# Causal attention with rotary positions and a top-8 mixture of experts

A Trainium2 kernel in raw Bass, and a series of changes to it. Each change is traced through the code, then its result is given.

The kernel normalises 1024 tokens, projects them to queries, keys, values and router logits, runs causal attention for 16 heads in four groups, and adds a top-8-of-64 expert layer. Each group has 12 steps: the tensor engine writes scores into the banks of `B_BANKS`, the scalar engine turns them into `probs` with `exps`, and `pv` accumulates the values in PSUM, from where `att_out` copies them to `att_raw`. The row maxima, transposes and output projections of the attention are "attention units" that rotate through `A_BANKS` and are drained by the vector engine. The experts run between groups 1 and 2, and their gathered results are added to `x_sb` rank by rank. Every engine has its own instruction stream, and hand-placed semaphores such as `s_bp`, `s_be`, `s_pv`, `s_acc`, `s_ap` and `s_ad` order them.

## The inputs

The reference program's inputs, by name, type and shape:

~~~text
L0_attn_x: float32 [1, 1024, 256]
L0_attn_wq: float32 [256, 256]
L0_attn_wk: float32 [256, 256]
L0_attn_wv: float32 [256, 256]
L0_attn_wo: float32 [256, 256]
L0_ffn_gate_weight: float32 [64, 256]
L0_ffn_w_gate: float32 [64, 256, 96]
L0_ffn_w_up: float32 [64, 256, 96]
L0_ffn_w_down: float32 [64, 96, 256]
~~~

## The kernel

This version passes the check below. Parts that the changes do not touch are left out, as marked.

~~~python
from contextlib import ExitStack
import concourse.bass as bass
from concourse import mybir
F32 = mybir.dt.float32
F32R = mybir.dt.float32r
BF16 = mybir.dt.bfloat16
I32 = mybir.dt.int32
U32 = mybir.dt.uint32
ALU = mybir.AluOpType
ACT = mybir.ActivationFunctionType
AX = mybir.AxisListType
P = 128
N = 1024
D = 256
NT = N // P
DC = D // P
H = 16
DK = D // H
HG = 4
G = H // HG
VW = 32
VC = 20
E = 64
K = 8
I = 96
W_ROW = DC * 2 * I
EXTRA = 32
EXTRA_BITS = 5
CAP = P + EXTRA
EG = 4
NG = E // EG
XR = 272
ID, SLOT_AT = D, D + K
XROWS = N * K + 2 * P
SPILL_UNITS = 2 * P
TURN = 21
SPILL_TURNS = 3
BIG = float(1 << 20)
SLOT_BASE = float(1 << 14)
GBUFS = 4
MASKED = -1.0e30
TAKEN = -3.0e38
EPS = 1e-5
LN_BATCHES = (0, 2, 5, NT)
BOUNDED = "the table is made of experts clamped to E - 1"
B_BANKS, PV_BANK, A_BANKS = (0, 1, 2), 3, (5, 6, 7)
RING, GU_BANKS, EXTRA_BANK = (0, 1, 2), (5, 3), 7
HALF = N // 2
CT = NT // 2
SLOTS = 3
STEPS = [(0, kt) for kt in reversed(range(CT))] + [(1, kt) for kt in reversed(range(NT))]
NS = len(STEPS)
MAXIMA_AT = ((-1, NS, 68), (0, CT, 176), (0, NS, 296), (1, NS, 464), (2, NS, 576))
SUMS_FROM = 16
OUT_START, LAST_OUT = 14, 36
NEG_LAG = 2
STAGE_DMAS = 5
BEFORE_EXPERTS = 2
def a_units(i):
    if i < CT:
        low, width = [], (i + 1) * P
    else:
        low, width = [((j,), 0, HALF, False) for j in range(HG)], (i + 1 - CT) * P
    heads = min(HG, HALF // width)
    return low + [(tuple(range(j, j + heads)), HALF if i >= CT else 0, width, True) for j in range(0, HG, heads)]
def queries(step):
    half, kt = STEPS[step]
    return max(kt * P, half * HALF), (half + 1) * HALF
def attention_order():
    stream = []
    for g in range(G):
        tiles = list(reversed(range(CT))) + list(reversed(range(CT, NT)))
        for n, i in enumerate(tiles):
            units = a_units(i)
            for u, (heads, _, width, _) in enumerate(units):
                stream.append((len(heads) * width // P, [("max", g, i, u)]))
                if u == min(NEG_LAG, len(units) - 1) and n == CT:
                    stream.append((0, [("neg", g, 0)]))
                if u == min(NEG_LAG, len(units) - 1) and n == 0 and g > 0:
                    stream.append((0, [("neg", g - 1, 1)]))
        if g == G - 1:
# ... lines 82 to 85 left out
    for g in range(-1, G + 1):
        for step in range(NS):
            for j in range(HG):
                here = at[(g, step, j)] = []
                if (step, j) == (7, HG - 1) and 0 <= g < G:
                    here += [("post", g, 0)]
                if (step, j) == (3, HG - 1) and g >= 1:
                    here += [("post", g - 1, 1)]
                if (g, step, j) == (1, 5, 3):
# ... lines 95 to 103 left out
                for (at_0, units_0), (at_1, units_1) in zip([((-1, 0), 0)] + marks, marks):
                    if at_0 < now <= at_1 or (at_0[1] == NS and (at_0[0] + 1, 0) < now <= at_1):
                        first = at_0[1] if at_0[0] == at_1[0] else 0
                        span = sum(weight[first:at_1[1]]) * HG
                        done = sum(weight[first:step]) * HG + weight[step] * (j + 1)
                        share = units_0 + (units_1 - units_0) * done // span
                        break
                while stream and (taken < share or stream[0][0] == 0):
                    work, units = stream.pop(0)
                    taken += work
                    here += units
    return at
def ring_order():
    order = [("x", 0, 0), ("x", 0, 1)]
    for n in range(NG):
        for p in range(2):
            order += [("x", n + 1, p)] if n + 1 < NG else []
            order += [("y", n, p)]
    return order
def build(nc, x, cos, sin, w_in, w_out, w_gu, w_down, out):
    ctx = ExitStack()
    with ctx:
        def sb(name, shape, dt=F32):
            return ctx.enter_context(nc.sbuf_tensor(name, shape, dt))
        def sem(name):
            return ctx.enter_context(nc.semaphore(name))
        def dram(name, shape, dt=F32):
            return nc.dram_tensor(name, shape, dt).ap()
        WIN = 3 * D + E
        LUMP = 2 * P
# ... lines 134 to 142 left out
        ident_b = sb("ident_b", [P, P], BF16)
        ones_b = sb("ones_b", [P, P], BF16)
        zero_b = sb("zero_b", [P, P], BF16)
        before_b = sb("before_b", [P, P], BF16)
        base_b = sb("base_b", [P, P], BF16)
        mask_kq = sb("mask_kq", [P, P], BF16)
        fill_b = sb("fill_b", [P, 512], BF16)
        zero = sb("zero", [P, 512])
        part = sb("part", [P, 1])
# ... lines 152 to 155 left out
        minus_half = sb("minus_half", [P, NT])
        v_aug = sb("v_aug", [P, NT, H, VC])
        mx = sb("mx", [P, 2, 2, HG, CT])
        mx_low = sb("mx_low", [P, 2, HG, CT])
        neg_hi = sb("neg_hi", [HG * CT, 2, 2, P], F32R)
        neg_lo = sb("neg_lo", [HG * CT, 2, 2, P], F32R)
        att_raw = sb("att_raw", [P, N])
        rec = sb("rec", [P, 4, HG])
        att = sb("att", [P, NT, D])
# ... lines 165 to 201 left out
        def front_sb(name, shape, dt=F32):
            return front.enter_context(nc.sbuf_tensor(name, shape, dt))
# ... lines 204 to 226 left out
        slot1 = [second.enter_context(nc.sbuf_tensor(name, [P, 2, HG, HALF], F32R)) for name in ("qz1", "kz1")]
# ... lines 228 to 236 left out
        def hidden_part(n):
            return work[0:I, h_at + n * h_size:h_at + (n + 1) * h_size].rearrange("p (e n) -> p e n", e=2)
# ... lines 239 to 244 left out
        part_hi = third.enter_context(nc.sbuf_tensor("part_hi", [P, 2, 4, LUMP], F32R))
        part_lo = third.enter_context(nc.sbuf_tensor("part_lo", [P, 2, 4, LUMP], F32R))
# ... lines 247 to 250 left out
        ps = ctx.enter_context(nc.psum_tensor("ps", [P, 8, 512], F32))
# ... lines 252 to 346 left out
        CONSTS = 11
        SPILL_LOADS = 16 * 3 * EG
        CLEARS = (4, 4, 2)
# ... lines 350 to 358 left out
        def a_bank(unit):
            return ps[:, A_BANKS[a_no[unit] % len(A_BANKS)], :]
        def b_no(g, step, j):
            return (g * NS + step) * HG + j
        def head_rows(tile, g, j, tile_no, rows_):
            c, t = divmod(tile_no, CT)
            return tile[g % SLOTS][0:rows_, c, j, t * P:(t + 1) * P]
        def ring_bank(kind, n, p):
            return ps[:, RING[ring_no[(kind, n, p)] % len(RING)], :]
        def wait_ring(eng, kind, n, p):
            turn = ring_no[(kind, n, p)] - len(RING)
            if turn >= 0:
                was, m, q = ring[turn]
                eng.wait_ge(s_Xe[q], m + 1) if was == "x" else eng.wait_ge(s_ye, 2 * m + q + 1)
        def gate_up_banks(p):
            return ps[0:I, GU_BANKS[p]:GU_BANKS[p] + 2, :]
        def token_half(tile, c, row=64):
            return tile[row:P, c, :, :].rearrange("p h n -> p (h n)")
        def loop_groups(eng, more, body):
            with eng.Fori(1, SPILL_TURNS + 1) as turn:
                with eng.If(turn <= more):
                    with eng.Fori(0, TURN) as u:
                        body(turn * TURN + u + (1 - TURN))
        def load_more(eng):
            return eng.value_load(steps_i[0:1, 0:1], min_val=0, max_val=SPILL_TURNS)
# ... lines 384 to 394 left out
            def store_parts(m):
                for w, (tile, ready) in enumerate(((part_hi, s_hi), (part_lo, s_lo))):
                    sp.wait_ge(ready, 2 * m + 2)
                    sp.dma_start(qk_parts[:, w, :].rearrange("(b p) n -> p b n", p=P)[:, :, m * LUMP:(m + 1) * LUMP],
                                 tile[:, m % 2, :, :].bitcast(F32)).then_inc(s_parts[m % 2], 16)
# ... lines 400 to 412 left out
            def place_negmax(g, c):
                sp.wait_ge(s_neg, neg_order.index((g, c)) + 1)
                for r, src in ((96, neg_hi), (97, neg_lo)):
                    sp.dma_start(qz[g % SLOTS][r:r + 1, c, :, :].bitcast(F32).rearrange("o h (i q) -> o (h i) q", q=P),
                                 src[:, g % 2, c, :].bitcast(F32)).then_inc(s_negd[g % SLOTS][c], 16)
# ... lines 418 to 428 left out
            def load_gate_up(n):
                sp.dma_start(wgu[n % 2], w_gu[n].rearrange("p e w -> p (e w)")).then_inc(s_wg[n % 2], 16)
            def load_down(n):
                sp.dma_start(wdn[n % 2][0:I, :], w_down[n].rearrange("i e d -> i (e d)")).then_inc(s_wd[n % 2], 16)
            def registers(table, top):
                _, v = nc.values_load_multi_w_load_instructions(
                    table, engines=[mybir.EngineType.SP], min_val=0, max_val=top,
                    skip_runtime_bounds_check_because=BOUNDED)
                return v
            def load_rows(n):
                b = n % 2
                at = registers(first_i[0:1, n * EG:(n + 1) * EG], N * K)
                for e in range(EG):
                    sp.dma_start(xe[b][:, e, :], xd[bass.ds(at[e], P), :]).then_inc(s_xm[b], 16)
                for e in range(EG):
                    sp.dma_start(xe[b][e * EXTRA:(e + 1) * EXTRA, EG, :],
                                 xd[bass.ds(at[e] + P, EXTRA), :]).then_inc(s_xx[b], 16)
# ... lines 446 to 501 left out
            def spill_group(s):
                sp.wait_ge(s_ssc, s * 16)
                sp.dma_start(drop_now[:, :], drop_spill[:, bass.ds(s, 1), :].rearrange("p s a -> p (s a)")).then_inc(s_spill, 16)
                load_spill(s)
# ... lines 506 to 526 left out
        def _(pool):
            chained = [0]
            def link(ins):
                chained[0] += 1
                ins.then_inc(s_pchain, 1)
                pool.wait_ge(s_pchain, chained[0])
# ... lines 533 to 537 left out
            def spare_keys(b, w):
                pool.memset(token_half(kz[b], w, 0).bitcast(F32), 1.0).then_inc(s_clear[b], 1)
            spare_keys(0, 0)
            for n, (lo, hi) in enumerate(zip(LN_BATCHES, LN_BATCHES[1:])):
                pool.wait_ge(s_var, hi)
                pool.tensor_tensor(rstd[:, lo:hi], var_eps[:, lo:hi], minus_half[:, lo:hi], ALU.pow).then_inc(s_rstd, 1)
                if n == 0:
                    spare_keys(0, 1)
                    pool.memset(ones[:, :], 1.0).then_inc(s_ones, 1)
            def constants(n):
                if n == 0:
                    link(pool.memset(ident_b[:, :], 0.0))
                    pool.affine_select(out=ident_b[:, :], in_=ident_b[:, :], compare_op=ALU.not_equal, fill=1.0, base=0,
                                       pattern=[[-1, P]], channel_multiplier=1).then_inc(s_const, 1)
                    pool.memset(ones_b[:, :], 1.0).then_inc(s_const, 1)
                    pool.memset(zero_b[:, :], 0.0).then_inc(s_const, 1)
                if n == 0:
                    pool.memset(chosen_before[:, 0, :], 0.0).then_inc(s_before, 1)
                if n == 1:
                    link(pool.memset(base_b[:, :], 0.0))
# ... lines 558 to 566 left out
                if n == 3:
                    pool.memset(fill_b[:, :], 0.0).then_inc(s_const, 1)
                if n == 4:
                    pool.iota(part[:, :], [[0, 1]], base=0, channel_multiplier=1,
                              allow_small_or_imprecise_dtypes=True).then_inc(s_const, 1)
                    pool.iota(part_i[:, 0:1], [[0, 1]], base=0, channel_multiplier=1).then_inc(s_const, 1)
                    pool.iota(unit_at[:, :], [[EXTRA, SPILL_UNITS]], base=0, channel_multiplier=0,
                              allow_small_or_imprecise_dtypes=True).then_inc(s_const, 1)
                if n == 6:
                    link(pool.memset(rows[:, :, D:XR], 0.0))
                    pool.iota(rows[:, :, ID], [[P * K, NT]], base=0, channel_multiplier=K,
                              allow_small_or_imprecise_dtypes=True).then_inc(s_pad, 1)
                if n == 5 and VC > DK + 1:
                    link(pool.memset(v_aug[:, :, :, DK + 1:VC], 0.0))
                if n == 5:
                    pool.memset(v_aug[:, :, :, DK:DK + 1], 1.0).then_inc(s_const, 1)
            def add_choices(t):
                pool.wait_ge(s_chosen, t)
                pool.wait_ge(s_before, t)
                pool.tensor_tensor(chosen_before[:, t, :], chosen_before[:, t - 1, :], chosen[:, t - 1, :],
                                   ALU.add).then_inc(s_before, 1)
            for t in range(NT):
# ... lines 589 to 607 left out
            def scatter(source, at, signal):
                pool.indirect_dma_start(yd[:, :], bass.IndirectOffsetOnAxis(ap=at, axis=0), source, None,
                                        bounds_check=N * K - 1, oob_is_err=False).then_inc(signal, 16)
            for n in range(NG):
                b = n % 2
# ... lines 613 to 619 left out
            def spill_group(s):
                pool.wait_ge(s_sye, s + 1)
                pool.sem_inc(s_sbeg, 1)
                scatter(yx_sb[0], dst[:, 0, EG:EG + 1], s_ssc)
# ... lines 624 to 628 left out
        def _(act):
            act.dma_start(cos_sb[:, :, :], cos).then_inc(s_rope_tab, 16)
            act.dma_start(sin_sb[:, :, :], sin).then_inc(s_rope_tab, 16)
            act.wait_ge(s_zero, 1)
            def zeros(lo, hi, n):
                return zero[lo:hi, :].rearrange("p (a n) -> p a n", a=1).to_broadcast([hi - lo, n, 512])
            act.dma_start(xd[N * K:XROWS, :].rearrange("(a p) d -> p a d", p=P),
                          zero[:, 0:XR].rearrange("p (a n) -> p a n", a=1).to_broadcast([P, 2, XR])).then_inc(s_filled, 16)
            def spare_queries(b, w):
                act.activation(token_half(qz[b], w).rearrange("p (a n) -> p a n", n=512), zeros(64, P, HG),
                               ACT.Copy).then_inc(s_clear[b], 1)
            spare_queries(0, 0)
            spare_queries(0, 1)
            def xT_out(t):
                act.wait_ge(s_xT, t + 1)
                act.activation(xnT[:, :, t * P:(t + 1) * P],
                               ps[:, t % 2, 0:DC * P].rearrange("p (c n) -> p c n", n=P), ACT.Copy).then_inc(s_xTe, 1)
            def v_out(t):
                act.wait_ge(s_projv, t + 1)
                bank = ps[:, 4 + t % 2, :]
                act.activation(logits[:, t, :], bank[:, D:D + E], ACT.Copy)
                act.activation(v_aug[:, t, :, 0:DK], bank[:, 0:D].rearrange("p (h c) -> p h c", c=DK),
                               ACT.Copy).then_inc(s_vlog, 1)
            def hi_out(t):
                m = t // 2
                act.wait_ge(s_qkT, t + 1)
                if m >= 2:
                    act.wait_ge(s_parts[m % 2], 32 * (m // 2))
                act.activation(part_hi[:, m % 2, :, t % 2 * P:(t % 2 + 1) * P],
                               ps[:, 6 + t % 2, :].rearrange("p (b n) -> p b n", n=P), ACT.Copy).then_inc(s_hi, 1)
            xT_out(0)
            for t in range(NT):
# ... lines 661 to 669 left out
                act.wait_ge(s_parts[b], 64)
            for w in range(2):
                act.activation(token_half(qz[2], w).rearrange("p (a n) -> p a n", n=512), zeros(64, P, HG), ACT.Copy)
                act.activation(token_half(kz[2], w).rearrange("p (a n) -> p a n", n=512), zeros(64, P, HG),
                               ACT.Copy, bias=1.0).then_inc(s_clear[2], 1)
            def exps(g, step, j):
                if (g, step) > (0, 1):
                    act.wait_ge(s_pv, g * NS + step - 1)
                lo, hi = queries(step)
                n = b_no(g, step, j)
                act.wait_ge(s_bp, n + 1)
                act.activation(probs[:, step % 2, j, lo % HALF:HALF],
                               ps[:, B_BANKS[n % len(B_BANKS)], lo % HALF:HALF],
                               ACT.Exp, scale=DK ** -0.5).then_inc(s_be, 1)
            def att_out(g, q):
                act.wait_ge(s_pv, g * NS + (CT, NS)[q])
                if g >= 1:
                    act.wait_ge(s_ap, a_no[("post", g - 1, q)] + 1)
                act.activation(att_raw[:, q * HALF:(q + 1) * HALF], ps[:, PV_BANK + q, :], ACT.Copy).then_inc(s_acc, 1)
            def tanh(n, p, width):
                act.wait_ge(s_gu, n * 2 + p + 1)
                act.activation(th[p][:, :, 0:width], gate_up_banks(p)[:, :, 0:width], ACT.Tanh,
                               scale=0.5).then_inc(s_th, 1)
            def xT_pair(n):
                act.wait_ge(s_X, n * 2 + 1)
                if n >= 2:
                    act.wait_ge(s_gu, 2 * n - 3)
                act.activation(xT[n % 2][:, 0:2, :, 0:P],
                               ring_bank("x", n, 0).rearrange("p (e c n) -> p e c n", e=2, c=DC),
                               ACT.Copy).then_inc(s_Xe[0], 1)
            def result(n, p):
                b = n % 2
                act.wait_ge(s_dn, n * 2 + p + 1)
                if p == 0 and n >= 2:
                    act.wait_ge(s_ysc[b], 16 * (EG + 1) * (n // 2))
                bank = ring_bank("y", n, p)
                for e in range(2):
                    i = 2 * p + e
                    last = act.activation(y_sb[b][:, i * D:(i + 1) * D], bank[:, e * D:(e + 1) * D], ACT.Copy)
                last.then_inc(s_ye, 1)
            def spare_result(n):
                act.wait_ge(s_dnx, n + 1)
                act.activation(yx_sb[n % 2], ps[:, EXTRA_BANK, D:2 * D], ACT.Copy).then_inc(s_yxe, 1)
            def spill_group(s):
                act.wait_ge(s_sgu, s + 1)
# ... lines 715 to 720 left out
                else:
                    act.wait_ge(s_ssc, s * 16)
                act.activation(yx_sb[0], ps[:, EXTRA_BANK, D:2 * D], ACT.Copy).then_inc(s_sye, 1)
            def experts():
                xT_pair(0)
# ... lines 726 to 729 left out
                    tanh(n, 0, CAP)
                    tanh(n, 1, CAP)
                    if n + 1 < NG:
                        xT_pair(n + 1)
                    result(n, 0)
                    result(n, 1)
                    spare_result(n)
                spill_group(0)
                act.wait_ge(s_table, 2)
                more = load_more(act)
                loop_groups(act, more, spill_group)
            for g in range(G):
                if g == BEFORE_EXPERTS:
                    att_out(g - 1, 1)
                    experts()
                for step in range(NS):
                    for j in range(HG):
                        exps(g, step, j)
                    if step == 1 and g > 0 and g != BEFORE_EXPERTS:
                        att_out(g - 1, 1)
                    if step == CT + 1:
                        att_out(g, 0)
            att_out(G - 1, 1)
            act.wait_ge(s_aT, 1)
            act.activation(attT[:, HALF:N], ps[:, 0, :], ACT.Copy).then_inc(s_aTe, 1)
        @block.tensor
        def _(pe):
            def x_transpose(t):
                pe.wait_ge(s_xn, t + 1)
                if t >= 2:
                    pe.wait_ge(s_xTe, t - 1)
                for c in range(DC):
                    last = pe.transpose(ps[:, t % 2, c * P:(c + 1) * P], rows[:, t, c * P:(c + 1) * P], ident[:, :])
                last.then_inc(s_xT, 1)
            def project(t):
                pe.wait_ge(s_xTe, t + 1)
                if t >= 2:
                    pe.wait_ge(s_rope, 3 * (t - 1))
                for c in range(DC):
                    last = pe.matmul(ps[:, 2 + t % 2, 0:2 * D], xnT[:, c, t * P:(t + 1) * P],
                                     w_in_sb[:, c, 0:2 * D], start=(c == 0), stop=(c == DC - 1))
                last.then_inc(s_proj, 1)
            def project_v(t):
                if t >= 2:
                    pe.wait_ge(s_vlog, t - 1)
                for c in range(DC):
                    last = pe.matmul(ps[:, 4 + t % 2, 0:WIN - 2 * D], xnT[:, c, t * P:(t + 1) * P],
                                     w_in_sb[:, c, 2 * D:WIN], start=(c == 0), stop=(c == DC - 1))
                last.then_inc(s_projv, 1)
            def qk_transpose(t):
                pe.wait_ge(s_rot, t + 1)
                if t >= 2:
                    pe.wait_ge(s_lo, t - 1)
                for b in range(4):
                    last = pe.transpose(ps[:, 6 + t % 2, b * P:(b + 1) * P], qk_rot[:, t % 2, b * P:(b + 1) * P],
                                        ident[:, :])
                last.then_inc(s_qkT, 1)
            pe.wait_ge(s_ident, 1)
            x_transpose(0)
            pe.wait_ge(s_wqk, 16)
            for t in range(NT):
                if t + 1 < NT:
                    x_transpose(t + 1)
                project(t)
                if t == 0:
                    pe.wait_ge(s_wload, 32)
                if t >= 1:
                    qk_transpose(t - 1)
                project_v(t)
            qk_transpose(NT - 1)
            pe.wait_ge(s_const, CONSTS)
            def counts():
                pe.wait_ge(s_chosen, NT)
                pe.wait_ge(s_before, NT)
                everywhere = chosen[:, :, :].rearrange("p t e -> p (t e)")
                pe.matmul(ps[:, 3, 0:E], ones_b[:, :], chosen_before[:, NT - 1, :], start=True, stop=False)
                pe.matmul(ps[:, 3, 0:E], ones_b[:, :], chosen[:, NT - 1, :], start=False, stop=True)
                pe.matmul(ps[:, 4, :], before_b[:, :], everywhere, start=True, stop=False)
                pe.matmul(ps[:, 4, :], base_b[:, :], everywhere, start=False, stop=False)
                pe.matmul(ps[:, 4, :], ones_b[:, :], chosen_before[:, :, :].rearrange("p t e -> p (t e)"),
                          start=False, stop=True).then_inc(s_cnt, 1)
            counts()
            pe.wait_ge(s_lo, NT)
            def a_free(unit):
                n = a_no[unit]
                if n >= len(A_BANKS):
                    pe.wait_ge(s_ad, n - len(A_BANKS) + 1)
                return a_bank(unit)
            def max_scores(g, i, u):
                heads, lo, width, diagonal = a_units(i)[u]
                if u == 0:
                    for c in range(1 if i < CT else 2):
                        pe.wait_ge(s_staged[g % SLOTS][c], 16 * STAGE_DMAS * (g // SLOTS + 1))
                    pe.wait_ge(s_clear[g % SLOTS], CLEARS[g % SLOTS])
                bank = a_free(("max", g, i, u))
                for n, j in enumerate(heads):
                    last = pe.matmul(bank[:, n * width:(n + 1) * width], head_rows(qz, g, j, i, 96),
                                     kz[g % SLOTS][0:96, lo // HALF, j, 0:width], start=True, stop=True,
                                     skip_group_check=True)
                    if diagonal:
                        last = pe.matmul(bank[:, (n + 1) * width - P:(n + 1) * width], mask_kq[:, :], ident_b[:, :],
                                         start=False, stop=True, skip_group_check=True)
                last.then_inc(s_ap, 1)
            def neg_transpose(g, c):
                bank = a_free(("neg", g, c))
                if c == 1:
                    pe.wait_ge(s_mx, g + 1)
                else:
                    pe.wait_ge(s_ad, a_no[("max", g, 0, 0)] + 1)
                pe.transpose(bank[0:HG * CT, 0:P], mx[:, g % 2, c, :, :].rearrange("p h i -> p (h i)"),
                             ident[:, :]).then_inc(s_ap, 1)
            def scores(g, step, j):
                half, kt = STEPS[step]
                lo, hi = queries(step)
                n = b_no(g, step, j)
                if n >= len(B_BANKS):
                    pe.wait_ge(s_be, n - len(B_BANKS) + 1)
                a = lo % HALF
                bank = ps[:, B_BANKS[n % len(B_BANKS)], :]
                last = pe.matmul(bank[:, a:HALF], head_rows(kz, g, j, kt, P), qz[g % SLOTS][:, half, j, a:HALF],
                                 start=True, stop=True, skip_group_check=True)
                if lo == kt * P:
                    last = pe.matmul(bank[:, a:a + P], ident_b[:, :], mask_kq[:, :], start=False, stop=True,
                                     skip_group_check=True)
                last.then_inc(s_bp, 1)
            def pv(g, step):
                half, kt = STEPS[step]
                lo, hi = queries(step)
                pe.wait_ge(s_be, b_no(g, step, HG - 1) + 1)
                if step in (0, CT):
                    if g >= 1:
                        pe.wait_ge(s_acc, 2 * (g - 1) + half + 1)
                    pe.matmul(ps[:, PV_BANK + half, :], zero_b[:, :], fill_b[:, :], start=True, stop=True)
                for j in range(HG):
                    last = pe.matmul(ps[VW * j:VW * j + VC, PV_BANK + half, lo % HALF:HALF],
                                     v_aug[:, kt, g * HG + j, :], probs[:, step % 2, j, lo % HALF:HALF],
                                     start=False, stop=True, skip_group_check=True)
                last.then_inc(s_pv, 1)
            def post(g, q):
                bank = a_free(("post", g, q))
                pe.wait_ge(s_acc, 2 * g + q + 1)
                for t in range(4):
                    last = pe.transpose(bank[:, t * P:(t + 1) * P], att_raw[:, (4 * q + t) * P:(4 * q + t + 1) * P],
                                        ident[:, :])
                last.then_inc(s_ap, 1)
            def spread_columns(q):
                bank = a_free(("table", q))
                pe.wait_ge(s_ones, 1)
                pe.wait_ge(s_spread, 1)
                lo, hi = ((0, 2 * SPILL_UNITS), (2 * SPILL_UNITS, 3 * SPILL_UNITS))[q]
                pe.matmul(bank[:, 0:hi - lo], ones[:, :], spread[:, lo:hi], start=True, stop=True).then_inc(s_ap, 1)
            def att_transpose(c, t):
                bank = a_free(("att", c, t))
                pe.wait_ge(s_att, (4, 2 * G - 1)[c])
                pe.transpose(bank[:, 0:P], att[:, t, c * P:(c + 1) * P], ident[:, :]).then_inc(s_ap, 1)
            def out_part(c, t):
                bank = a_free(("out", c, t))
                pe.wait_ge(s_ad, a_no[("att", c, t)] + 1)
                pe.matmul(bank[:, 0:D], (attT_first, attT)[c][:, t * P:(t + 1) * P], w_out_sb[:, c, :],
                          start=True, stop=True).then_inc(s_ap, 1)
            def transpose_pair(n, p):
                if p == 0:
# ... lines 892 to 923 left out
            def down(n, p):
                pe.wait_ge(s_h, n * 2 + p + 1)
                wait_ring(pe, "y", n, p)
                bank = ring_bank("y", n, p)
                for e in range(2):
                    last = pe.matmul(bank[:, e * D:(e + 1) * D], hh[p][:, e, 0:P],
                                     wdn[n % 2][0:I, (2 * p + e) * D:(2 * p + e + 1) * D], start=True, stop=True)
                last.then_inc(s_dn, 1)
            def spare_down(n):
                pe.wait_ge(s_Xxe, min(n + 2, NG))
                for e in range(EG):
                    last = pe.matmul(ps[EXTRA * e:EXTRA * (e + 1), EXTRA_BANK, D:2 * D], hh[e // 2][:, e % 2, P:CAP],
                                     wdn[n % 2][0:I, e * D:(e + 1) * D], start=True, stop=True, skip_group_check=True)
                last.then_inc(s_dnx, 1)
            def spill_group(s):
# ... lines 939 to 949 left out
                for e in range(EG):
                    for w in range(2):
                        at_bank = (2 * e + w) * EXTRA
                        for c in range(DC):
                            at = e * W_ROW + (2 * c + w) * I
                            last = pe.matmul(ps[0:I, GU_BANKS[0], at_bank:at_bank + EXTRA], wgu[0][:, at:at + I],
                                             xT[0][:, e, c, P:CAP], start=(c == 0), stop=(c == DC - 1),
                                             skip_group_check=True)
                last.then_inc(s_sgu, 1)
                pe.wait_ge(s_sh, s + 1)
                for e in range(EG):
                    last = pe.matmul(ps[EXTRA * e:EXTRA * (e + 1), EXTRA_BANK, D:2 * D], spill_h[:, e, :],
                                     wdn[0][0:I, e * D:(e + 1) * D], start=True, stop=True, skip_group_check=True)
                last.then_inc(s_sdn, 1)
            def experts():
# ... lines 965 to 967 left out
                transpose_spare(0)
                pe.wait_ge(s_acc, 2 * BEFORE_EXPERTS)
                for n in range(NG):
                    gate_up(n, 0)
# ... lines 972 to 989 left out
            for g in range(-1, G + 1):
                if g == BEFORE_EXPERTS:
                    pv(g - 1, NS - 1)
                    experts()
                for step in range(NS):
                    half, kt = STEPS[step]
                    if step in (0, CT) and 0 <= g < G:
                        pe.wait_ge(s_negd[g % SLOTS][half], 32 * (g // SLOTS + 1))
                    if step == 0 and g == 0:
                        pe.wait_ge(s_smap, 1)
                    for j in range(HG):
                        if 0 <= g < G:
                            scores(g, step, j)
                        for kind, *what in a_at[(g, step, j)]:
                            make[kind](*what)
                        if j == 1 and 0 <= g < G and step >= 1:
                            pv(g, step - 1)
                        if j == 1 and g >= 1 and g != BEFORE_EXPERTS and step == 0:
                            pv(g - 1, NS - 1)
            pe.wait_ge(s_att, 2 * G)
# ... lines 1010 to 1013 left out
            for m in range(CT // 2):
                for t in (2 * m, 2 * m + 1):
                    last = pe.matmul(ps[:, 1 + m, t % 2 * D:(t % 2 + 1) * D], attT[:, (CT + t) * P:(CT + t + 1) * P],
                                     w_out_sb[:, 1, :], start=True, stop=True)
                last.then_inc(s_op, 1)
        @block.vector
        def _(dve):
            chained = [0]
            def link(ins):
                chained[0] += 1
                ins.then_inc(s_vchain, 1)
                dve.wait_ge(s_vchain, chained[0])
            def measure(t):
                dve.wait_ge(s_x[t], 16)
                link(dve.bn_stats(stats[:, t, :], x_sb[:, t, :]))
                link(dve.bn_aggr(moments[:, t, :], stats[:, t, :]))
                dve.tensor_scalar(var_eps[:, t:t + 1], moments[:, t, 1:2], EPS, None, ALU.add).then_inc(s_var, 1)
            def normalise(t):
                dve.wait_ge(s_rstd, sum(t >= border for border in LN_BATCHES))
                dve.tensor_scalar(rows[:, t, 0:D], x_sb[:, t, :], moments[:, t, 0:1], rstd[:, t:t + 1],
                                  ALU.subtract, ALU.mult).then_inc(s_xn, 1)
# ... lines 1035 to 1040 left out
                def table(tab):
                    return tab[:, t, :].rearrange("p (a c) -> p a c", a=1).to_broadcast([P, heads, DK])
# ... lines 1043 to 1055 left out
            def top(t):
                dve.wait_ge(s_vlog, t + 1)
                dve.max(top_v[:, t, :], logits[:, t, :]).then_inc(s_top, 1)
            def replace(t):
                dve.wait_ge(s_top, t + 1)
                dve.match_replace(slot_map[:, t, :], top_v[:, t, :], logits[:, t, :], TAKEN).then_inc(s_rep, 1)
            def choose(t):
                dve.wait_ge(s_rep, t + 1)
                dve.tensor_tensor(chosen[:, t, :], slot_map[:, t, :], logits[:, t, :], ALU.not_equal).then_inc(s_chosen, 1)
# ... lines 1065 to 1074 left out
                    normalise(t + LN_BATCHES[1] + 1)
                if t >= 2:
                    choose(t - 2)
                if t >= 1:
                    top(t - 1)
                    lo_out(t - 1)
                    replace(t - 1)
            top(NT - 1)
            choose(NT - 2)
            replace(NT - 1)
            choose(NT - 1)
            lo_out(NT - 1)
            def by_expert(vector):
                return vector[:, :].rearrange("p (a e) -> p a e", a=1).to_broadcast([P, NT, E])
            dve.wait_ge(s_const, CONSTS)
            def count_and_map():
                dve.wait_ge(s_cnt, 1)
                dve.wait_ge(s_ones, 1)
                counted = ps[:, 4, :].rearrange("p (t e) -> p t e", e=E)
                link(dve.tensor_copy(cnt[:, :], ps[:, 3, 0:E]))
                link(dve.tensor_tensor_scan(c_end[:, :], ones[:, 0:E], cnt[:, :], 0.0, ALU.mult, ALU.add))
                link(dve.scalar_tensor_tensor(first_row[:, :], c_end[:, :], 1.0, cnt[:, :], ALU.add, ALU.subtract))
                link(dve.tensor_tensor(slot_map[:, :, :], counted, by_expert(first_row), ALU.add))
                dve.sem_inc(s_smap, 1)
                dve.wait_ge(s_pad, 1)
                for t in range(NT):
                    dve.max(slot_f[:, t, :], slot_map[:, t, :]).then_inc(s_slotf, 1)
                    dve.max(rows[:, t, SLOT_AT:SLOT_AT + K], slot_map[:, t, :]).then_inc(s_row, 1)
                    dve.wait_ge(s_slotf, t + 1)
                    dve.tensor_scalar(slot_i[:, t, :], slot_f[:, t, :], -1.0 - SLOT_BASE, None, ALU.add).then_inc(s_sloti, 1)
            count_and_map()
            def differences():
                dve.tensor_tensor(logits[:, :, :], logits[:, :, :], top_v[:, :, 0:1].to_broadcast([P, NT, E]),
                                  ALU.subtract).then_inc(s_d, 1)
            def weights():
                dve.wait_ge(s_e, 1)
                link(dve.tensor_tensor(logits[:, :, :], logits[:, :, :], chosen[:, :, :], ALU.mult))
                link(dve.tensor_reduce(top_s[:, :], logits[:, :, :], AX.X, ALU.add))
                link(dve.reciprocal(top_r[:, :], top_s[:, :]))
# ... lines 1114 to 1186 left out
            def use_max(g, i, u):
# ... lines 1188 to 1193 left out
                dve.tensor_reduce(best, bank, AX.X, ALU.max).then_inc(s_ad, 1)
                if i == CT and u == len(a_units(i)) - 1:
                    dve.wait_ge(s_ad, a_no[unit] + 1)
                    dve.tensor_tensor(mx[:, g % 2, 1, :, :], mx[:, g % 2, 1, :, :], mx_low[:, g % 2, :, :],
# ... lines 1198 to 1209 left out
            def use_post(g, q):
                unit = ("post", g, q)
                dve.wait_ge(s_ap, a_no[unit] + 1)
                bank = a_bank(unit).rearrange("p (t h c) -> p t h c", h=HG, c=VW)
                link(dve.reciprocal(rec[:, :, :].rearrange("p t (h a) -> p t h a", a=1), bank[:, :, :, DK:DK + 1]))
                dve.tensor_tensor(
# ... lines 1216 to 1220 left out
                dve.sem_inc(s_ad, 1)
            summed, projected = [0], {}
            def use_att(c, t):
                unit = ("att", c, t)
                if (c, t) == (0, 0):
                    dve.wait_ge(s_scat, 16 * NT * K)
                dve.wait_ge(s_ap, a_no[unit] + 1)
                dve.tensor_copy((attT_first, attT)[c][:, t * P:(t + 1) * P], a_bank(unit)[:, 0:P]).then_inc(s_ad, 1)
            def use_out(c, t):
                unit = ("out", c, t)
                dve.wait_ge(s_ap, a_no[unit] + 1)
                if summed[0]:
                    dve.wait_ge(s_rsum, summed[0])
                projected[t] = a_no[unit] + 1
                dve.tensor_tensor(x_sb[:, t, :], a_bank(unit)[:, 0:D], x_sb[:, t, :], ALU.add).then_inc(s_ad, 1)
# ... lines 1236 to 1245 left out
            def xT_pair(n):
                dve.wait_ge(s_X, n * 2 + 2)
                if n >= 2:
                    dve.wait_ge(s_gu, 2 * n - 2)
                dve.tensor_copy(xT[n % 2][:, 2:4, :, 0:P], ring_bank("x", n, 1)
                                .rearrange("p (e c n) -> p e c n", e=2, c=DC)).then_inc(s_Xe[1], 1)
            def xT_spare(n):
                dve.wait_ge(s_Xx, n + 1)
                if n >= 2:
                    dve.wait_ge(s_gu, 2 * n - 2)
                dve.tensor_copy(xT[n % 2][:, :, :, P:CAP].rearrange("p e c n -> p c e n"),
                                ps[:, EXTRA_BANK, 0:D].rearrange("p (c e n) -> p c e n", c=DC, e=EG)).then_inc(s_Xxe, 1)
# ... lines 1258 to 1309 left out
                        weights()
                    if 3 <= n < 3 + K:
                        weights_of_rank(n - 3, 0)
                        weights_of_rank(n - 3, 1)
                spill_group(0)
                dve.wait_ge(s_table, 2)
                more = load_more(dve)
                loop_groups(dve, more, spill_group)
            def sum_rank(t, k):
                if k == 0:
                    dve.wait_ge(s_g[t % GBUFS], 16 * (t // GBUFS + 1))
                if summed[0]:
                    dve.wait_ge(s_rsum, summed[0])
                if t in projected:
                    dve.wait_ge(s_ad, projected[t])
                last = dve.scalar_tensor_tensor(x_sb[:, t, :], gathered[t % GBUFS][:, k, :], w_rank[:, t, k:k + 1],
                                                x_sb[:, t, :], ALU.mult, ALU.add)
                last.then_inc(s_rsum, 1)
                summed[0] += 1
                if k == K - 1:
                    dve.wait_ge(s_rsum, summed[0])
                    dve.sem_inc(s_sum, 1)
                    dve.sem_inc(s_comb, 1)
            prepare = {(0, 5): drops, (0, 9): spill_counts, (1, 2): spill_units}
            use = {"att": use_att, "out": use_out, "table": tables, "max": use_max, "neg": use_neg, "post": use_post}
            for g in range(-1, G + 1):
                if g == BEFORE_EXPERTS:
                    experts()
                for step in range(NS):
                    for j in range(HG):
                        for kind, *what in a_at[(g, step, j)]:
                            use[kind](*what)
                        turn = ((g - BEFORE_EXPERTS) * NS + step) * HG + j - SUMS_FROM
                        if 0 <= turn < NT * K:
                            sum_rank(turn // K, turn % K)
                    if (g, step) in prepare:
                        prepare[(g, step)]()
            dve.wait_ge(s_ad, len(a_order))
            for m in range(CT // 2):
# ... lines 1349 to 1351 left out
def kernel(**inputs):
# ... lines 1353 to 1359 left out
    sin = np.repeat(np.sin(ang), 2, axis=1).astype(f32) * np.tile(np.array([-1, 1], f32), DK // 2)
    def by_tile(a):
        return np.ascontiguousarray(a.reshape(NT, P, DK).transpose(1, 0, 2))
# ... lines 1363 to 1371 left out
    arrays = {k: np.ascontiguousarray(v) for k, v in arrays.items()}
    nc = bacc.Bacc("TRN2", target_bir_lowering=False, num_devices=1)
    args = [nc.dram_tensor(k, v.shape, mybir.dt.from_np(v.dtype), kind="ExternalInput").ap() for k, v in arrays.items()]
    out = nc.dram_tensor("out", (N, D), F32, kind="ExternalOutput").ap()
# ... lines 1376 to 1379 left out
~~~

## The check

Each version is built for the chip and then run in the instruction-level simulator with its race detector on. The run must end, and the outputs must be finite and agree with the reference within bounds. A version can fail by a data race (a PSUM bank conflict among them), a semaphore race, a deadlock, NaN or inf, wrong values, a read of memory that it has not written, or a refusal by the build. The simulator fills memory that was never written with NaN and refuses most reads of bytes that still belong to an earlier tile.

## Change 1, to the kernel above

~~~diff
--- before.py
+++ after.py
@@ -685,7 +685,7 @@
                 act.wait_ge(s_pv, g * NS + (CT, NS)[q])
                 if g >= 1:
                     act.wait_ge(s_ap, a_no[("post", g - 1, q)] + 1)
-                act.activation(att_raw[:, q * HALF:(q + 1) * HALF], ps[:, PV_BANK + q, :], ACT.Copy).then_inc(s_acc, 1)
+                act.activation(att_raw[:, q * HALF:(q + 1) * HALF], ps[:, PV_BANK, :], ACT.Copy).then_inc(s_acc, 1)
             def tanh(n, p, width):
                 act.wait_ge(s_gu, n * 2 + p + 1)
                 act.activation(th[p][:, :, 0:width], gate_up_banks(p)[:, :, 0:width], ACT.Tanh,
@@ -745,9 +745,9 @@
                 for step in range(NS):
                     for j in range(HG):
                         exps(g, step, j)
-                    if step == 1 and g > 0 and g != BEFORE_EXPERTS:
+                    if step == 0 and g > 0 and g != BEFORE_EXPERTS:
                         att_out(g - 1, 1)
-                    if step == CT + 1:
+                    if step == CT:
                         att_out(g, 0)
             att_out(G - 1, 1)
             act.wait_ge(s_aT, 1)
@@ -804,9 +804,9 @@
                 everywhere = chosen[:, :, :].rearrange("p t e -> p (t e)")
                 pe.matmul(ps[:, 3, 0:E], ones_b[:, :], chosen_before[:, NT - 1, :], start=True, stop=False)
                 pe.matmul(ps[:, 3, 0:E], ones_b[:, :], chosen[:, NT - 1, :], start=False, stop=True)
-                pe.matmul(ps[:, 4, :], before_b[:, :], everywhere, start=True, stop=False)
-                pe.matmul(ps[:, 4, :], base_b[:, :], everywhere, start=False, stop=False)
-                pe.matmul(ps[:, 4, :], ones_b[:, :], chosen_before[:, :, :].rearrange("p t e -> p (t e)"),
+                pe.matmul(ps[:, B_BANKS[1], :], before_b[:, :], everywhere, start=True, stop=False)
+                pe.matmul(ps[:, B_BANKS[1], :], base_b[:, :], everywhere, start=False, stop=False)
+                pe.matmul(ps[:, B_BANKS[1], :], ones_b[:, :], chosen_before[:, :, :].rearrange("p t e -> p (t e)"),
                           start=False, stop=True).then_inc(s_cnt, 1)
             counts()
             pe.wait_ge(s_lo, NT)
@@ -857,11 +857,11 @@
                 lo, hi = queries(step)
                 pe.wait_ge(s_be, b_no(g, step, HG - 1) + 1)
                 if step in (0, CT):
-                    if g >= 1:
-                        pe.wait_ge(s_acc, 2 * (g - 1) + half + 1)
-                    pe.matmul(ps[:, PV_BANK + half, :], zero_b[:, :], fill_b[:, :], start=True, stop=True)
+                    if g >= 1 or half == 1:
+                        pe.wait_ge(s_acc, 2 * g + half)
+                    pe.matmul(ps[:, PV_BANK, :], zero_b[:, :], fill_b[:, :], start=True, stop=True)
                 for j in range(HG):
-                    last = pe.matmul(ps[VW * j:VW * j + VC, PV_BANK + half, lo % HALF:HALF],
+                    last = pe.matmul(ps[VW * j:VW * j + VC, PV_BANK, lo % HALF:HALF],
                                      v_aug[:, kt, g * HG + j, :], probs[:, step % 2, j, lo % HALF:HALF],
                                      start=False, stop=True, skip_group_check=True)
                 last.then_inc(s_pv, 1)
@@ -1090,7 +1090,7 @@
             def count_and_map():
                 dve.wait_ge(s_cnt, 1)
                 dve.wait_ge(s_ones, 1)
-                counted = ps[:, 4, :].rearrange("p (t e) -> p t e", e=E)
+                counted = ps[:, B_BANKS[1], :].rearrange("p (t e) -> p t e", e=E)
                 link(dve.tensor_copy(cnt[:, :], ps[:, 3, 0:E]))
                 link(dve.tensor_tensor_scan(c_end[:, :], ones[:, 0:E], cnt[:, :], 0.0, ALU.mult, ALU.add))
                 link(dve.scalar_tensor_tensor(first_row[:, :], c_end[:, :], 1.0, cnt[:, :], ALU.add, ALU.subtract))
~~~

The change accumulates both query halves in `PV_BANK`, moves each in-loop `att_out` one step earlier, adjusts the `s_acc` waits in `pv`, and moves one `counts` sum to `B_BANKS[1]`. Two things are to be checked: whether each `att_out` that a clearing `pv` awaits through `s_acc` needs no `scores` queued behind that `pv`, and whether `count_and_map` finishes reading `B_BANKS[1]` before `scores` writes it.

`pv(g, CT)` clears bank 3 once `s_acc` reaches 2g + 1, the increment of `att_out(g, 0)`. That copy stands after `exps(g, 4, 3)` and waits for `s_pv` at 12g + 4, which `pv(g, 3)` supplies. The tensor queue holds `scores(g, 4, 1)`, `pv(g, 3)`, `scores(g, 4, 2)` to `scores(g, 5, 1)`, then `pv(g, 4)`, so all of step 4's scores are ahead of the clear. For g of 1 or more, `pv(g, 0)` awaits 2g, from `att_out(g - 1, 1)`. That copy needs step 0's scores and `pv(g - 1, NS - 1)`, while `pv(g, 0)` is queued behind `scores(g, 1, 1)`. For g = 2 both the last `pv` and its copy precede `experts()`. No awaited copy needs a score behind the waiting `pv`.

`scores` first writes `B_BANKS[1]` at n = 1, in group 0. Ahead of it stands `pe.wait_ge(s_smap, 1)`. The vector engine raises `s_smap` after `link` has awaited the `slot_map` addition, which reads `counted`. Units of the pass g = -1 write banks 5, 6 and 7, so the sums survive until they are read.

Verdict: it passes the check.

Result: the version passed the check.

## Change 2, to the kernel above

~~~diff
--- before.py
+++ after.py
@@ -1325,9 +1325,8 @@
                 last = dve.scalar_tensor_tensor(x_sb[:, t, :], gathered[t % GBUFS][:, k, :], w_rank[:, t, k:k + 1],
                                                 x_sb[:, t, :], ALU.mult, ALU.add)
                 last.then_inc(s_rsum, 1)
-                summed[0] += 1
                 if k == K - 1:
-                    dve.wait_ge(s_rsum, summed[0])
+                    dve.wait_ge(s_rsum, t * K + K)
                     dve.sem_inc(s_sum, 1)
                     dve.sem_inc(s_comb, 1)
             prepare = {(0, 5): drops, (0, 9): spill_counts, (1, 2): spill_units}
~~~

The change removes the increment of `summed[0]` in `sum_rank` and computes the last-rank `s_rsum` threshold from `t` and `K`. Two things are to be checked: whether each `sum_rank` reads `x_sb[:, t, :]` only after a wait that covers the previous rank's write, and whether `use_out` is ordered after any `sum_rank` that wrote the same `x_sb` tile.

`summed` starts as `[0]`, and the removed line was the increment in `sum_rank`. At zero, `if summed[0]:` emits no wait on `s_rsum` between ranks. `sum_rank(0, 0)` is turn 0, at group 2, step 4, j = 0, and `sum_rank(0, 1)` is turn 1, at j = 1. Both read and write `x_sb[:, 0, :]`. The `s_g` wait is emitted only for k = 0, and a wait on `projected[t]` concerns the projection's addition, not a rank. Nothing awaits the first rank's `s_rsum` increment before the second rank reads the tile. Program order does not supply it: the Trainium skill's page "VectorE: DVE Perf Modes" states that the drain does not make a same-engine read-after-write safe.

The new threshold `t * K + K` counts eight increments for each tile through `t`, but it comes after the eighth rank was issued. `use_out` tests the same `summed[0]` and loses its wait too, a second fault against ranks in flight. The second rank of the first tile is already exposed, so the race on `x_sb` is met there.

Verdict: it fails with a data race.

Result: the version failed with a data race.

~~~text
RaceCondition: Single-core race (core 0)
READ(x_sb) without proper synchronization with prior op WRITE(x_sb) which is DVE instruction #526, but this READ is only synchronized with DVE instructions through #523.
Prior Instruction I-6928 : DVE TensorScalarPtr wait:S[results_gathered0]>=16 out=[dt.float32@x_sb_set:[[2048, 128], [1, 256]]] in=[dt.float32@work_set:[[8192, 128], [1, 256]], dt.float32@w_rank_set:[[64, 128], [1, 1]], dt.float32@x_sb_set:[[2048, 128], [1, 256]]] op0=AluOpType.mult reverse0=False op1=AluOpType.add reverse1=False apply_transpose=False is_tensor_scalar_addr=False is_scalar_tensor_tensor=True is_tensor_tensor_scan=False negate_second_output=False  update:S[rank_added]++1
[cut]
~~~

## Change 3, on top of change 1

~~~diff
--- before.py
+++ after.py
@@ -43,7 +43,7 @@
 EPS = 1e-5
 LN_BATCHES = (0, 2, 5, NT)
 BOUNDED = "the table is made of experts clamped to E - 1"
-B_BANKS, PV_BANK, A_BANKS = (0, 1, 2), 3, (5, 6, 7)
+B_BANKS, PV_BANK, A_BANKS = (0, 1, 2), 3, (4, 5, 6, 7)
 RING, GU_BANKS, EXTRA_BANK = (0, 1, 2), (5, 3), 7
 HALF = N // 2
 CT = NT // 2
~~~

The change adds bank 4 to `A_BANKS`, so that attention units rotate through four PSUM banks instead of three. Two things are to be checked: whether the vector engine has drained every attention unit in bank 4 before `gate_up` writes that bank, and whether `v_out` has finished reading bank 4 before the first `max_scores` writes it.

`a_bank` sends one unit in four to bank 4, and `a_free` makes unit n wait for `s_ad` at n - 3, so a bank is refilled only after its previous unit was drained. `gate_up_banks(1)` spans banks 3 and 4. On the vector queue, the `use[kind]` calls for passes -1 to 1 stand ahead of `experts()`. `gate_up(0, 1)` multiplies experts 2 and 3 of `xT[0]`, whose `[:, 2:4, :, 0:P]` part the vector engine writes in `xT_pair(0)`, behind those calls. VectorE's queue is a strict FIFO, as the Trainium skill's page "PSUM — Partial Sum Buffer" states, so this operand exists only after the units were drained.

`v_out(t)` reads bank 4 + t % 2, which makes `v_out(6)` the last on bank 4. `counts()` opens with `pe.wait_ge(s_chosen, NT)`. `choose(t)` awaits `s_rep`, `replace(t)` awaits `s_top`, and `top(t)` awaits `s_vlog` at t + 1, so eight choices require all eight `v_out`. `max_scores` is queued behind `counts()`, whose sums use banks 3 and 1. Bank 4 is free for the first unit.

Verdict: it passes the check.

Result: the version passed the check.

## Change 4, on top of change 1

~~~diff
--- before.py
+++ after.py
@@ -804,9 +804,9 @@
                 everywhere = chosen[:, :, :].rearrange("p t e -> p (t e)")
                 pe.matmul(ps[:, 3, 0:E], ones_b[:, :], chosen_before[:, NT - 1, :], start=True, stop=False)
                 pe.matmul(ps[:, 3, 0:E], ones_b[:, :], chosen[:, NT - 1, :], start=False, stop=True)
-                pe.matmul(ps[:, B_BANKS[1], :], before_b[:, :], everywhere, start=True, stop=False)
-                pe.matmul(ps[:, B_BANKS[1], :], base_b[:, :], everywhere, start=False, stop=False)
-                pe.matmul(ps[:, B_BANKS[1], :], ones_b[:, :], chosen_before[:, :, :].rearrange("p t e -> p (t e)"),
+                pe.matmul(ps[:, 4, :], before_b[:, :], everywhere, start=True, stop=False)
+                pe.matmul(ps[:, 4, :], base_b[:, :], everywhere, start=False, stop=False)
+                pe.matmul(ps[:, 4, :], ones_b[:, :], chosen_before[:, :, :].rearrange("p t e -> p (t e)"),
                           start=False, stop=True).then_inc(s_cnt, 1)
             counts()
             pe.wait_ge(s_lo, NT)
@@ -1090,7 +1090,7 @@
             def count_and_map():
                 dve.wait_ge(s_cnt, 1)
                 dve.wait_ge(s_ones, 1)
-                counted = ps[:, B_BANKS[1], :].rearrange("p (t e) -> p t e", e=E)
+                counted = ps[:, 4, :].rearrange("p (t e) -> p t e", e=E)
                 link(dve.tensor_copy(cnt[:, :], ps[:, 3, 0:E]))
                 link(dve.tensor_tensor_scan(c_end[:, :], ones[:, 0:E], cnt[:, :], 0.0, ALU.mult, ALU.add))
                 link(dve.scalar_tensor_tensor(first_row[:, :], c_end[:, :], 1.0, cnt[:, :], ALU.add, ALU.subtract))
~~~

The change moves the three-matmul sum of `counts` from `B_BANKS[1]` to bank 4 and points `counted` at the same bank. Two things are to be checked: whether nothing writes bank 4 between `s_cnt` and the `slot_map` addition that reads `counted`, and whether `v_out` has finished with bank 4 before `counts` starts its sum there.

After the diff the sum of `counts` and the view `counted` both name bank 4, and `s_cnt` is raised by the last of the three matmuls. TensorE completes matmuls in program order, so the signal covers the whole sum. In the version it starts from, `scores` writes `B_BANKS`, 0 to 2, attention units write `A_BANKS`, 5 to 7, and `pv` writes `PV_BANK`, 3, for both halves. `gate_up_banks(1)` does span banks 3 and 4, but `experts()` comes at group 2. The tensor engine must first pass `pe.wait_ge(s_smap, 1)` in group 0, and `s_smap` is raised after `link` has awaited the `slot_map` addition. Bank 4 therefore stays untouched until `counted` has been read.

`v_out(t)` reads bank 4 + t % 2, for bank 4 last at t = 6, and signals `s_vlog`. `counts` waits for `s_chosen` at 8. Each `choose(t)` follows `replace(t)` through `s_rep`, that follows `top(t)` through `s_top`, and `top(t)` awaits `s_vlog` at t + 1. Eight choices imply eight finished `v_out`, so the sum starts on an idle bank.

Verdict: it passes the check.

Result: the version passed the check.
